# A change to a kernel

A Trainium2 kernel in Tile for eight cores. Each change is traced through the code before it is run; then its result is given, and at the end why.

## The inputs

From the reference program:

~~~python
kernel_name = 'mk_rec_standalone_d1_rec_r8_ec5f32'
_drawn_inputs = setup_float32
def setup_float32(seed: int=0):
    np.random.seed(seed)
    _w = jnp.asarray
    def _rec_inputs():
        import jax
        import jax.numpy as jnp
        _rk = jax.random.key(0)
        r_x0 = jax.random.bernoulli(jax.random.fold_in(_rk, 1), 1e-05, (1024, 12500)).astype(jnp.float32)
        r_x1 = jax.random.bernoulli(jax.random.fold_in(_rk, 2), 2e-05, (1024, 6250)).astype(jnp.float32)
        r_x2 = jax.random.bernoulli(jax.random.fold_in(_rk, 3), 5e-05, (1024, 2500)).astype(jnp.float32)
        r_x3 = jax.random.bernoulli(jax.random.fold_in(_rk, 4), 0.0001, (1024, 1250)).astype(jnp.float32)
        r_x4 = jax.random.bernoulli(jax.random.fold_in(_rk, 5), 0.0002, (1024, 625)).astype(jnp.float32)
        r_x5 = jax.random.bernoulli(jax.random.fold_in(_rk, 6), 0.0005, (1024, 250)).astype(jnp.float32)
        r_x6 = jax.random.bernoulli(jax.random.fold_in(_rk, 7), 0.001, (1024, 1000)).astype(jnp.float32)
        r_x7 = jax.random.bernoulli(jax.random.fold_in(_rk, 8), 0.002, (1024, 500)).astype(jnp.float32)
        r_x8 = jax.random.bernoulli(jax.random.fold_in(_rk, 9), 0.005, (1024, 200)).astype(jnp.float32)
        r_x9 = jax.random.bernoulli(jax.random.fold_in(_rk, 10), 0.01, (1024, 100)).astype(jnp.float32)
        return (r_x0, r_x1, r_x2, r_x3, r_x4, r_x5, r_x6, r_x7, r_x8, r_x9)
    r_x0, r_x1, r_x2, r_x3, r_x4, r_x5, r_x6, r_x7, r_x8, r_x9 = _rec_inputs()
    def _L0_rec_setup():
        import jax, jax.numpy as jnp
        import numpy as np
        VOCABS = [12500, 6250, 2500, 1250, 625, 250, 1000, 500, 200, 100]
        BATCH = 1024
        EMB_DIM = 64
        key = jax.random.key(0)
        inp = {}
        for i, v in enumerate(VOCABS):
            key, k_idx, k_w = jax.random.split(key, 3)
            idx = jax.random.randint(k_idx, (BATCH,), 0, v)
            inp[f'x{i}'] = jax.nn.one_hot(idx, v, dtype=jnp.float32)
            inp[f'w{i}'] = jax.random.normal(k_w, (v, EMB_DIM), dtype=jnp.float32) * 0.05
        return inp
    _L0_rec_all = _L0_rec_setup()
    _L0_rec_in = {k: v for k, v in _L0_rec_all.items() if k in ('w0', 'w1', 'w2', 'w3', 'w4', 'w5', 'w6', 'w7', 'w8', 'w9')}
    del _L0_rec_all
    return {'r_x0': r_x0, 'r_x1': r_x1, 'r_x2': r_x2, 'r_x3': r_x3, 'r_x4': r_x4, 'r_x5': r_x5, 'r_x6': r_x6, 'r_x7': r_x7, 'r_x8': r_x8, 'r_x9': r_x9, 'L0_rec_w0': _L0_rec_in['w0'], 'L0_rec_w1': _L0_rec_in['w1'], 'L0_rec_w2': _L0_rec_in['w2'], 'L0_rec_w3': _L0_rec_in['w3'], 'L0_rec_w4': _L0_rec_in['w4'], 'L0_rec_w5': _L0_rec_in['w5'], 'L0_rec_w6': _L0_rec_in['w6'], 'L0_rec_w7': _L0_rec_in['w7'], 'L0_rec_w8': _L0_rec_in['w8'], 'L0_rec_w9': _L0_rec_in['w9']}
def setup_float32(seed=0):
    import zlib
    import numpy as np
    out = dict(_drawn_inputs(seed))
    spreads = {}
    factors = {}
    for name, (base, spread) in spreads.items():
        noise = np.random.default_rng([zlib.crc32(name.encode()), seed]).standard_normal(out[name].shape)
        drawn = base * np.exp(spread * noise) if base else spread * noise
        out[name] = jnp.asarray(drawn.astype(out[name].dtype))
    for name, factor in factors.items():
        out[name] = (out[name] * factor).astype(out[name].dtype)
    return out
def setup_inputs():
    return {k: jnp.asarray(v).astype(jnp.bfloat16) for k, v in setup_float32(0).items()}
~~~

## The kernel

This version passes the check below. Lines that stand in the diff are not repeated here, as marked.

~~~python
# ... lines 1 to 4 stand in the diff
BF = mybir.dt.bfloat16
F32 = mybir.dt.float32
U32 = mybir.dt.uint32
ET = mybir.EngineType
ACTF = mybir.ActivationFunctionType
ALU = mybir.AluOpType
# ... lines 11 to 334 stand in the diff
~~~

## The check

Each version is built for the chip and then run in the instruction-level simulator with its race detector on. The run must end, and the outputs must be finite and agree with the reference within bounds. A version can fail by a data race, a semaphore race, a deadlock, NaN or inf, wrong values, a read of memory that it has not written, or a refusal by the build. The simulator fills memory that was never written with NaN and refuses most reads of bytes that still belong to an earlier tile. Tile gives a tile its slot at its first write; tiles of one tag take their slots in the order in which the code first writes them, while other ready work may be reordered; a deadlock over slots is found when the kernel is built. The race detector takes semaphore waits and drains, with what follows from them, as order. Queue order serves between TensorE's matmuls and transposes, except in the row-tile case below; on another engine it does not order a compute instruction's write after an earlier compute instruction's read, whatever the distance. It also counts as data races, when nothing orders them, two engines on one PSUM bank and 32-partition quadrant, reads included; two matmuls from different row tiles of one tiling mode into one bank and quadrant; and two Pool instructions in which different Q7 cores both read or both write the same 16 partitions, the cores being counted from each operand's start partition. A wait on an engine's compute instruction covers its earlier compute instructions. Most reads of SBUF or PSUM bytes last written under another tensor's name are refused, padding included.

## Change 1, to the kernel above

~~~diff
--- before.py
+++ after.py
@@ -1,4 +1,3 @@
-import math
 import numpy as np
 from concourse import bass, mybir
 from concourse.libnrt import PhysicalAddress, get_dma_mask_from_physical, logical_to_physical_core_id
@@ -11,324 +10,419 @@
 V = [12500, 6250, 2500, 1250, 625, 250, 1000, 500, 200, 100]
 NH = 8
 XW = 896
-WID = [896, 832]
-NJ = [14, 13]
-SEGS = [
-    [(0, 0, 5), (320, 5, 5), (640, 10, 4)],
-    [(0, 0, 5), (320, 5, 5), (640, 10, 1), (704, 11, 1), (768, 12, 1)],
-]
-TSEG = [
-    [(0, 0, 5, 1, 5), (160, 5, 5, 1, 5), (320, 10, 4, 1, 4)],
-    [(0, 0, 5, 1, 5), (160, 5, 5, 1, 5), (320, 10, 3, 32, 1)],
-]
+NXT = 4
+NPS = 3
+END = 1000
 def input_shard_spec():
     return {}
-def entries(rank, half):
-    every = [0, 1, 2] if half == 0 else [0, 1, 2, 3, 4]
-    one = {
-        1: (0, 0, 828, 0, 4, 828),
-        2: (0, 3312, 828, 0, 4, 828),
-        3: (0, 6624, 829, 0, 4, 829),
-        0: (0, 9940, 640, 0, 4, 640),
-        4: (1, 0, 781, 0, 4, 781),
-        5: (1, 3122, 782, 0, 4, 782),
-    }
-    if rank in one:
-        return [one[rank] + (0, every)]
-    if half == 0:
-        return [(2, 0, 620, 0, 4, 640, 0, [0, 1]), (6, 0, 248, 0, 4, 256, 640, [2])]
-    return [
-        (3, 0, 310, 0, 4, 320, 0, [0]),
-        (4, 0, 310, 0, 2, 315, 320, [1]),
-        (7, 0, 240, 2, 2, 260, 320, [1]),
-        (5, 0, 62, 0, 4, 64, 640, [2]),
-        (8, 0, 50, 0, 4, 50, 704, [3]),
-        (9, 0, 50, 0, 2, 50, 768, [4]),
-    ]
-def block_of(rank, h):
-    return h if rank < 6 else (h // 2 + 4 * (rank - 6))
-def pads(rank, half):
-    per_group = []
+class Part:
+    def __init__(self, table, off, g0, starts, width, lo=0, hi=None):
+        self.t, self.off, self.g0, self.starts, self.width = table, off, g0, starts, width
+        self.lo, self.hi = lo, hi
+def plan(rank):
+    if rank == 0:
+        segs = [(0, 5), (320, 5)]
+        parts = [(0, 0, 0, [9940 + 640 * g for g in range(4)], 640)]
+    elif rank <= 5:
+        segs = [(0, 4), (256, 4), (512, 5)]
+        base, wd, t = {1: (0, 828, 0), 2: (3312, 828, 0), 3: (6624, 829, 0), 4: (0, 782, 1), 5: (3122, 782, 1)}[rank]
+        parts = [(t, 0, 0, [base + wd * g for g in range(4)], wd)]
+    elif rank == 6:
+        segs = [(0, 5), (320, 5), (640, 4)]
+        parts = [
+            (2, 0, 0, [0, 620, 1240, 1860], 640),
+            (7, 640, 0, [0, 248], 256),
+            (5, 640, 2, [0], 256),
+        ]
+    else:
+        segs = [(0, 5), (320, 5), (640, 4)]
+        parts = [
+            (3, 0, 0, [0, 310, 620, 930], 320),
+            (4, 320, 0, [0, 310], 320),
+            (8, 320, 2, [0], 256),
+            (9, 320, 3, [0], 100),
+            (6, 640, 0, [0, 248, 496, 744], 256),
+        ]
+    return segs, parts
+SLOTS = {
+    6: [(2, [(0, 0, 128), (1, 0, 128)]), (5, [(2, 64, 32)]), (7, [(2, 0, 64)])],
+    7: [(3, [(0, 0, 128)]), (4, [(1, 0, 64)]), (6, [(2, 0, 128)]), (8, [(1, 64, 32)]), (9, [(1, 96, 32)])],
+}
+SENDS = {6: [(0, 1, 192), (1, 1, 384), (2, 1, 512)], 7: [(0, 2, 256), (2, 1, 448), (3, 2, 576)]}
+def x_loads(rank, h):
+    segs, parts = plan(rank)
+    out = []
+    for t, off, g0, starts, wd in parts:
+        stride = starts[1] - starts[0] if len(starts) > 1 else 0
+        groups = [(g0, starts, wd)]
+        if h == NH - 1 and starts[-1] + wd > V[t]:
+            groups = [(g0, starts[:-1], wd)] if len(starts) > 1 else []
+            groups.append((g0 + len(starts) - 1, starts[-1:], V[t] - starts[-1]))
+        for gg, ss, ww in groups:
+            mine = [i for i, (c, n) in enumerate(segs) if c < off + ww and off < c + 64 * n]
+            cuts = [mine]
+            if h in (0, NH - 1) and len(mine) > 1:
+                cuts = [[i] for i in mine]
+            for cut in cuts:
+                a = max(off, segs[cut[0]][0])
+                c, n = segs[cut[-1]]
+                b = min(off + ww, c + 64 * n)
+                out.append((cut, t, a, gg, len(ss), stride, ss[0] + a - off, b - a))
+    return out
+def x_pads(rank, h):
+    segs, _ = plan(rank)
+    width = segs[-1][0] + 64 * segs[-1][1]
+    holes = []
     for g in range(4):
-        cov = sorted((e[6], e[6] + e[5]) for e in entries(rank, half) if e[3] <= g < e[3] + e[4])
-        at, holes = 0, []
-        for a, b in cov + [(WID[half], WID[half])]:
+        cov = sorted((a, a + wd) for _, _, a, gg, ng, _, _, wd in x_loads(rank, h) if gg <= g < gg + ng)
+        at = 0
+        for a, b in cov + [(width, width)]:
             if a > at:
-                holes.append((at, a))
+                holes.append([g, 1, at, a])
             at = max(at, b)
-        per_group.append(holes)
-    holes = sorted({iv for p in per_group for iv in p})
-    merged = []
-    for a, b in holes:
-        if merged and a <= merged[-1][1]:
-            merged[-1][1] = max(b, merged[-1][1])
-        else:
-            merged.append([a, b])
-    return [(0, 128, a, b) for a, b in merged]
-def pads_first(rank, half):
-    es = entries(rank, half)
-    return any(e[5] % 2 or e[4] < 4 for e in es)
-def w_loads(rank, half):
-    out = []
-    for t, r0, s, g0, ng, wd, off, segs in entries(rank, half):
-        for si in segs:
-            col, j0, nj = SEGS[half][si]
-            lo = col - off
-            run, segw = 2 * nj, 64 * nj
-            n = min(wd - lo, segw)
-            if n <= 0:
+    if {(a, b) for _, _, a, b in holes} and all((0, 1) and sum(1 for q in holes if q[2:] == p[2:]) == 4 for p in holes):
+        return [[0, 4, a, b] for a, b in sorted({(a, b) for _, _, a, b in holes})]
+    return holes
+def w_plan(rank):
+    segs, parts = plan(rank)
+    loads, clears, zeroed = [], [], set()
+    for t, off, g0, starts, wd in parts:
+        for si, (c, n) in enumerate(segs):
+            if not (c < off + wd and off < c + 64 * n):
                 continue
-            whole = [g for g in range(ng) if r0 + g * s + lo + segw <= V[t]]
-            assert whole == list(range(len(whole)))
-            nw = len(whole)
-            if nw:
-                out.append((t, j0, nj, 32 * g0, 32 * nw, (r0 + lo) * 64, [[s * 64, nw], [run * 64, 32], [1, run * 64]], run * 64))
-            for g in range(nw, ng):
-                full, rem = n // run, n % run
-                base = (r0 + g * s + lo) * 64
-                if full:
-                    out.append((t, j0, nj, 32 * (g0 + g), full, base, [[run * 64, full], [1, run * 64]], run * 64))
-                if rem:
-                    out.append((t, j0, nj, 32 * (g0 + g) + full, 1, base + full * run * 64, [[rem * 64, 1], [1, rem * 64]], rem * 64))
-    return out
-def masks(rank):
-    m = np.ones((128, 8), np.float32)
-    if rank < 6:
-        m[:, 4] = 0.0
-    else:
-        for g in range(3):
-            m[32 * g + 30 : 32 * g + 32, 0] = 0.0
-            m[32 * g + 31, 1] = 0.0
-            m[32 * g + 31, 2] = 0.0
-            m[32 * g + 31, 5] = 0.0
-        m[31, 3] = 0.0
-        m[64:, 3] = 0.0
-        m[:64, 4] = 0.0
-        m[88:90, 4] = 0.0
-    m[:, 6] = m[:, 3] + m[:, 4]
-    return m
+            run, lo = 2 * n, c - off
+            need = min(wd - lo, 64 * n)
+            full = [g for g, s in enumerate(starts) if s + lo + 64 * n <= V[t]]
+            other = [g for g in range(len(starts)) if g not in full]
+            if len(starts) < 4 or need < 64 * n and t >= 2:
+                zeroed.add(si)
+            if full:
+                d = starts[1] - starts[0] if len(starts) > 1 else 0
+                loads.append((si, 32 * (g0 + full[0]), 32 * len(full), t, starts[full[0]] + lo, run, d, len(full), 32))
+            for g in other:
+                zeroed.add(si)
+                rows = V[t] - starts[g] - lo
+                if rows >= run:
+                    loads.append((si, 32 * (g0 + g), rows // run, t, starts[g] + lo, run, 0, 1, rows // run))
+                if rows % run:
+                    loads.append((si, 32 * (g0 + g) + rows // run, 1, t, starts[g] + lo + rows // run * run, rows % run, 0, 1, 1))
+            for g in range(1, len(starts)):
+                dup = min(starts[g - 1] + wd, V[t]) - starts[g] - lo
+                if dup > 0:
+                    np_, rem = divmod(dup, run)
+                    assert rem == 0 and np_ <= 2
+                    clears.append((32 * (g0 + g), np_, si, run))
+    if rank == 5:
+        clears.append((0, 1, 0, 6))
+    return loads, clears, zeroed
+def phys_of(logical, node):
+    return PhysicalAddress.from_phys(logical_to_physical_core_id(logical, node, trn_type="TRN2"), node_id=node)
+class Track:
+    def __init__(self, engines, sems):
+        self.e, self.s = engines, sems
+        self.n = {k: 0 for k in engines}
+        self.seen = {k: {} for k in engines}
+        self.wr, self.rd = {}, {}
+    def wait(self, eng, token, **kw):
+        sem, val, name = token
+        if self.seen[eng].get(name, 0) < val:
+            self.e[eng].wait_ge(sem, val, **kw)
+            self.seen[eng][name] = val
+    def mark(self, key, token):
+        self.wr.setdefault(key, []).append(token)
+    def need(self, eng, reads, writes, strict=False):
+        toks = []
+        for k in reads:
+            toks += self.wr.get(k, [])
+        for k in writes:
+            toks += [t for t in self.wr.get(k, []) + self.rd.get(k, []) if strict or t[2] != eng]
+        best = {}
+        for t in toks:
+            if t[2] == eng == "pe":
+                continue
+            if t[1] > best.get(t[2], (None, 0, None))[1]:
+                best[t[2]] = t
+        for t in best.values():
+            self.wait(eng, t)
+    def op(self, eng, fn, reads=(), writes=(), more=False):
+        self.need(eng, reads, writes)
+        inst = fn()
+        self.n[eng] += 1
+        inst.then_inc(self.s[eng], 1)
+        tok = (self.s[eng], self.n[eng], eng)
+        for k in writes:
+            if more:
+                self.wr.setdefault(k, []).append(tok)
+            else:
+                self.wr[k] = [tok]
+                self.rd[k] = []
+        for k in reads:
+            self.rd.setdefault(k, []).append(tok)
+        return tok
+    def close(self):
+        for k, e in self.e.items():
+            left = END - self.n[k]
+            assert left > 0
+            e.drain().then_inc(self.s[k], left)
 def kernel(tc, ins, outs):
     nc = tc.nc
     xs = [ins[f"r_x{i}"] for i in range(10)]
     ws = [ins[f"L0_rec_w{i}"] for i in range(10)]
     out = outs[0]
-    mask_dram = nc.inline_tensor(np.stack([masks(r) for r in range(8)]), name="seg_masks")
-    eye = np.zeros((128, 256), np.float32)
-    eye[:, :128] = np.eye(128)
-    eye[:, 128:] = -0.5 * np.eye(128)
-    eye_dram = nc.inline_tensor(eye.astype(mybir.dt.np(BF)), name="eyes")
+    eye_dram = nc.inline_tensor(np.eye(128).astype(mybir.dt.np(BF)), name="eyes")
     def dram(t, offset, pattern):
         return bass.AP(t.tensor if hasattr(t, "tensor") else t, offset, pattern)
     import contextlib
     with contextlib.ExitStack() as st:
         pool = st.enter_context(tc.sbuf_pool(name="sb", bufs=1))
-        work = st.enter_context(tc.sbuf_pool(name="work", bufs=3))
-        pe_ps = st.enter_context(tc.psum_pool(name="pe_ps", bufs=2))
-        pr_ps = st.enter_context(tc.psum_pool(name="pr_ps", bufs=2))
+        pps = st.enter_context(tc.psum_pool(name="pps", bufs=1))
         x = [pool.tile([128, 4 * XW], BF, name=f"x{h}") for h in range(NH)]
-        w = [pool.tile([128, NJ[i] * 128], BF, name=f"w{i}") for i in range(2)]
-        w1 = pool.tile([128, 2, 640], BF, name="wmask")
-        wam = pool.tile([128, 1152], BF, name="wam")
-        w2 = [pool.tile([128, NJ[i] * 128], BF, name=f"wsq{i}") for i in range(2)]
-        msk = pool.tile([128, 8], F32, name="msk")
-        eyeb = pool.tile([128, 256], BF, name="eyeb")
-        stg = [pool.tile([128, 8 * 128], BF, name=f"stg{b}") for b in range(8)]
-        ot = [pool.tile([128, 704], BF, name=f"ot{b}") for b in range(8)]
+        w = pool.tile([128, 14 * 128], BF, name="w")
+        w2 = pool.tile([128, 14 * 128], BF, name="wsq")
+        xt = [pool.tile([128, 14 * 128], F32, name=f"xt{i}") for i in range(NXT)]
+        x2 = [pool.tile([128, 14 * 256], BF, name=f"xsq{i}") for i in range(NXT)]
+        eye = pool.tile([128, 128], BF, name="eye")
+        raw = [pool.tile([128, 384], BF, name=f"raw{b}") for b in range(NH)]
+        stg = [pool.tile([128, 896], BF, name=f"stg{b}") for b in range(NH)]
+        ot = [pool.tile([128, 704], BF, name=f"ot{b}") for b in range(NH)]
+        tq = [pool.tile([128, 192], F32, name=f"tq{i}") for i in range(2)]
+        ps = [pps.tile([128, 1024], F32, name=f"ps{i}") for i in range(NPS)]
+        red = [pps.tile([128, 512], F32, name=f"red{i}") for i in range(2)]
+        E = {"sp": nc.sync, "act": nc.scalar, "pool": nc.gpsimd, "dve": nc.vector, "pe": nc.tensor}
+        S = {k: tc.alloc_semaphore(f"s_{k}", fresh=True) for k in E}
         sx = [tc.alloc_semaphore(f"sx{h}", fresh=True) for h in range(NH)]
-        sw = [tc.alloc_semaphore(f"sw{i}", fresh=True) for i in range(2)]
-        sz = tc.alloc_semaphore("sz", fresh=True)
-        xinc = [16, 96]
-        nwl = [max(len(w_loads(r, i)) for r in range(8)) for i in range(2)]
-        NPAD = 8
-        done = {}
-        for h in range(NH):
-            done[(sx[h], xinc[h % 2] + NPAD if h % 2 else 32 + NPAD)] = [x[h][:]]
-        WA = 16 * (nwl[0] + 1)
-        WB = 16 * nwl[1] + 1
-        done[(sw[0], WA + 1)] = [w[0][:], msk[:]]
-        done[(sw[1], WB)] = [w[1][:]]
-        done[(sz, 2)] = []
-        engines = [nc.sync, nc.scalar, nc.gpsimd, nc.vector]
-        with tc.tile_critical(name="loads", done=done):
-            nc.gpsimd.memset(w[0][:].bitcast(U32), 0).then_inc(sz, 1)
-            nc.gpsimd.memset(w[1][:].bitcast(U32), 0).then_inc(sz, 1)
-            for arm in nc.switch_core_id(engines=engines, n=256):
+        sxx = {(h, s): tc.alloc_semaphore(f"sx{h}_{s}", fresh=True) for h in (0, NH - 1) for s in range(3)}
+        sw = [tc.alloc_semaphore(f"sw{s}", fresh=True) for s in range(3)]
+        swp = [tc.alloc_semaphore(f"swp{s}", fresh=True) for s in range(3)]
+        se = tc.alloc_semaphore("se", fresh=True)
+        ssend = tc.alloc_semaphore("ssend", fresh=True)
+        srecv = [tc.alloc_semaphore(f"srecv{b}", fresh=True) for b in range(NH)]
+        everything = [t[:] for t in [*x, w, w2, *xt, *x2, eye, *raw, *stg, *tq, *ps, *red]]
+        done = {(S[k], END): list(everything) for k in E}
+        with tc.tile_critical(name="all", done=done):
+            for arm in nc.switch_core_id(engines=list(E.values()), n=256):
                 rank = arm.logical % 8
-                def pad_memsets(h, eng):
-                    n = 0
-                    x3 = x[h][:].rearrange("p (k c) -> p k c", k=4)
-                    for p0, np_, a, b in pads(rank, h % 2):
+                T = Track(E, S)
+                segs, _ = plan(rank)
+                ns = len(segs)
+                j0s = [sum(n for _, n in segs[:i]) for i in range(ns)]
+                slots = SLOTS.get(rank, [(None, [(i, 0, 128) for i in range(ns)])])
+                nsl = len(slots)
+                loads, clears, zeroed = w_plan(rank)
+                wcount = [[0, 0, 0], [0, 0, 0]]
+                def wcols(si, rows):
+                    a = j0s[si] * 128
+                    return slice(a, a + rows * 64)
+                for si in sorted(zeroed):
+                    sl = wcols(si, 2 * segs[si][1])
+                    T.op("pool", lambda: nc.gpsimd.memset(w[:, sl].bitcast(U32), 0), writes=[("w", si)])
+                def load_w(l, eng):
+                    si, p0, np_, t, row, rows, d, ng, nr = l
+                    T.need(eng, [], [("w", si)] if si in zeroed else [], strict=True)
+                    T.e[eng].dma_start(
+                        out=w[p0 : p0 + np_, wcols(si, rows)],
+                        in_=dram(ws[t], row * 64, [[d * 64, ng], [rows * 64, nr], [1, rows * 64]]),
+                    ).then_inc((swp if eng == "pool" else sw)[si], 16)
+                    wcount[eng == "pool"][si] += 16
+                split = min(len(loads), 4)
+                for l in loads[:split]:
+                    load_w(l, "act")
+                def pad(h, eng):
+                    for g, ng, a, b in x_pads(rank, h):
+                        p0, np_ = 32 * g, 32 * ng
                         if a % 2:
-                            eng.memset(x3[p0 : p0 + np_, :, a : a + 1], 0.0).then_inc(sx[h], 1)
-                            n += 1
+                            v = x[h][:].rearrange("p (k c) -> p k c", k=4)[p0 : p0 + np_, :, a : a + 1]
+                            T.op(eng, lambda: T.e[eng].memset(v, 0.0), writes=[("xp", h)], more=True)
                             a += 1
                         if b > a:
-                            assert b % 2 == 0
-                            x32 = x[h][:].bitcast(U32).rearrange("p (k c) -> p k c", k=4)
-                            eng.memset(x32[p0 : p0 + np_, :, a // 2 : b // 2], 0).then_inc(sx[h], 1)
-                            n += 1
-                    assert n <= NPAD, n
-                    if n < NPAD:
-                        eng.sem_inc(sx[h], NPAD - n)
-                def x_load(h, eng):
-                    blk = block_of(rank, h)
-                    es = entries(rank, h % 2)
+                            v = x[h][:].bitcast(U32).rearrange("p (k c) -> p k c", k=4)[p0 : p0 + np_, :, a // 2 : b // 2]
+                            T.op(eng, lambda: T.e[eng].memset(v, 0), writes=[("xp", h)], more=True)
+                def load_x(h):
+                    T.need("sp", [("xp", h)], [])
+                    total = {}
                     x3 = x[h][:].rearrange("p (k c) -> p k c", k=4)
-                    if pads_first(rank, h % 2):
-                        eng.wait_ge(sx[h], NPAD)
-                    for t, r0, s, g0, ng, wd, off, _ in es:
-                        eng.dma_start(
-                            out=x3[32 * g0 : 32 * (g0 + ng), :, off : off + wd],
-                            in_=dram(xs[t], blk * 128 * V[t] + r0, [[s, ng], [V[t], 128], [1, wd]]),
-                        ).then_inc(sx[h], 16)
-                    want = 96 if h % 2 else 32
-                    if 16 * len(es) < want:
-                        eng.sem_inc(sx[h], want - 16 * len(es))
-                def w_load(half, eng):
-                    ls = w_loads(rank, half)
-                    if half == 1 and rank < 6:
-                        ls = [l for l in ls if l[1] >= 10]
-                    for t, j0, nj, p0, np_, off, pat, n in ls:
-                        eng.dma_start(out=w[half][p0 : p0 + np_, j0 * 128 : j0 * 128 + n], in_=dram(ws[t], off, pat)).then_inc(sw[half], 16)
-                    if len(ls) < nwl[half]:
-                        eng.sem_inc(sw[half], 16 * (nwl[half] - len(ls)))
+                    for cut, t, a, g0, ng, d, c, wd in x_loads(rank, h):
+                        sem, name = (sxx[h, cut[0]], f"sx{h}_{cut[0]}") if h in (0, NH - 1) else (sx[h], f"sx{h}")
+                        nc.sync.dma_start(
+                            out=x3[32 * g0 : 32 * (g0 + ng), :, a : a + wd],
+                            in_=dram(xs[t], h * 128 * V[t] + c, [[d, ng], [V[t], 128], [1, wd]]),
+                        ).then_inc(sem, 16)
+                        old = total.get(name, (sem, 0, set()))
+                        total[name] = (sem, old[1] + 16, old[2] | set(cut))
+                    for name, (sem, n, cut) in total.items():
+                        for s in cut:
+                            T.wr[("x", h, s)] = [(sem, n, name)] + T.wr.get(("xp", h), [])
                 for h in range(NH):
-                    pad_memsets(h, nc.vector if h < 2 else nc.gpsimd)
-                x_load(0, nc.sync)
-                nc.scalar.dma_start(out=msk[:], in_=dram(mask_dram, rank * 1024, [[8, 128], [1, 8]])).then_inc(sw[0], 16)
-                nc.scalar.wait_ge(sz, 2)
-                w_load(0, nc.scalar)
-                x_load(1, nc.sync)
-                nc.sync.wait_ge(sz, 2)
-                w_load(1, nc.sync)
-                nc.gpsimd.wait_ge(sw[0], WA)
-                if rank == 5:
-                    nc.gpsimd.memset(w[0][0:1, 0:128], 0.0).then_inc(sw[0], 1)
-                    nc.gpsimd.wait_ge(sw[0], WA + 1)
+                    pad(h, "dve")
+                    load_x(h)
+                    if h == 0:
+                        for l in loads[split:]:
+                            load_w(l, "pool")
+                if rank == 0:
+                    nc.scalar.dma_start(out=eye[:], in_=eye_dram[:, :]).then_inc(se, 16)
+                    T.wr["eye"] = [(se, 16, "se")]
+                for si in range(ns):
+                    T.wr[("w", si)] = [(sw[si], wcount[0][si], f"sw{si}"), (swp[si], wcount[1][si], f"swp{si}")]
+                for p0, np_, si, rows in clears:
+                    T.op("dve", lambda: nc.vector.memset(w[p0 : p0 + np_, wcols(si, rows)], 0.0), writes=[("w", si)], more=True)
+                for si in range(ns):
+                    sl = wcols(si, 2 * segs[si][1])
+                    T.op("act", lambda: nc.scalar.activation(out=w2[:, sl], in_=w[:, sl], func=ACTF.Square), reads=[("w", si)], writes=[("w2", si)])
+                def transpose(h, s):
+                    c, n = segs[s]
+                    src = x[h][:].bitcast(F32).rearrange("p (k c) -> p k c", k=4)[:, :, c // 2 : c // 2 + 32 * n]
+                    src = src.rearrange("p k (r j) -> p j k r", r=32)
+                    dst = xt[h % NXT][:, j0s[s] * 128 : (j0s[s] + n) * 128]
+                    T.op("dve", lambda: nc.vector.transpose(out=dst, in_=src), reads=[("x", h, s)], writes=[("xt", h % NXT, s)])
+                def square(h, s, eng, a, b, part):
+                    lo = j0s[s] * 256
+                    o = x2[h % NXT][:, lo + a : lo + b]
+                    i = xt[h % NXT][:].bitcast(BF)[:, lo + a : lo + b]
+                    fn = {
+                        "act": lambda: nc.scalar.activation(out=o, in_=i, func=ACTF.Square),
+                        "dve": lambda: nc.vector.tensor_tensor(out=o, in0=i, in1=i, op=ALU.mult),
+                        "pool": lambda: nc.gpsimd.tensor_tensor(out=o, in0=i, in1=i, op=ALU.mult),
+                    }[eng]
+                    T.op(eng, fn, reads=[("xt", h % NXT, s)], writes=[("x2", h % NXT, s, part)])
+                def view(t, s):
+                    return t.rearrange("p (j r two) -> p j r two", two=2, r=128)
+                def products(h):
+                    p = ps[h % NPS]
+                    xv = view(xt[h % NXT][:].bitcast(BF), 0)
+                    for i, (_, pieces) in enumerate(slots):
+                        o = p[:, 512 - 64 * (nsl - i) : 512 - 64 * (nsl - i) + 64]
+                        total = sum(2 * segs[s][1] for s, _, _ in pieces)
+                        at = 0
+                        for s, p0, np_ in pieces:
+                            def go():
+                                nonlocal at
+                                for j in range(j0s[s], j0s[s] + segs[s][1]):
+                                    for par in range(2):
+                                        m = nc.tensor.matmul(
+                                            o,
+                                            lhsT=xv[p0 : p0 + np_, j, :, par],
+                                            rhs=w[p0 : p0 + np_, j * 128 + par * 64 : j * 128 + par * 64 + 64],
+                                            start=at == 0,
+                                            stop=at == total - 1,
+                                        )
+                                        at += 1
+                                return m
+                            T.op("pe", go, reads=[("xt", h % NXT, s), ("w", s)], writes=[("ps", h % NPS)], more=at > 0 or i > 0)
+                def squares(h, order):
+                    p = ps[h % NPS]
+                    xv = view(x2[h % NXT][:], 0)
+                    total = sum(2 * n for _, n in segs)
+                    at = 0
+                    for s in order:
+                        def go():
+                            nonlocal at
+                            for j in range(j0s[s], j0s[s] + segs[s][1]):
+                                for par in range(2):
+                                    m = nc.tensor.matmul(
+                                        p[:, 512:576],
+                                        lhsT=xv[:, j, :, par],
+                                        rhs=w2[:, j * 128 + par * 64 : j * 128 + par * 64 + 64],
+                                        start=at == 0,
+                                        stop=at == total - 1,
+                                    )
+                                    at += 1
+                            return m
+                        T.op(
+                            "pe", go,
+                            reads=[("x2", h % NXT, s, q) for q in range(2)] + [("w2", s)],
+                            writes=[("ps", h % NPS)], more=True,
+                        )
+                def finish_step(h):
+                    n = 64 * (nsl + 1)
+                    src = ps[h % NPS][:, 576 - n : 576]
+                    if rank == 0:
+                        T.op("act", lambda: nc.scalar.activation(out=stg[h][:, 0:128], in_=src, func=ACTF.Copy), reads=[("ps", h % NPS)], writes=[("stg", h)])
+                    else:
+                        T.op("act", lambda: nc.scalar.activation(out=raw[h][:, 0:n], in_=src, func=ACTF.Copy), reads=[("ps", h % NPS)], writes=[("raw", h)])
+                root = phys_of(arm.logical - rank, arm.node_id_4)
+                def mask_from(phys):
+                    return get_dma_mask_from_physical(phys % 128, root.phys)
+                def ndma(r):
+                    return bin(mask_from(phys_of(arm.logical - rank + r, arm.node_id_4).phys)).count("1")
+                nsent = 0
+                def send(h):
+                    nonlocal nsent
+                    T.need("pool", [("raw", h)], [])
+                    mask = mask_from(int(arm))
+                    def go(o, i):
+                        nonlocal nsent
+                        nc.gpsimd.remote_dma(o, i, srecv[h], ssend, root.pnc, root.rid, mask)
+                        nsent += bin(mask).count("1")
+                    if rank < 6:
+                        go(stg[h][:, rank * 128 : rank * 128 + 128], raw[h][:, 0:128])
+                    else:
+                        for s0, n, col in SENDS[rank]:
+                            go(ot[h][:, col : col + 64 * n], raw[h][:, 64 * s0 : 64 * (s0 + n)])
+                        q = 768 + 64 * (rank - 6)
+                        go(stg[h][:, q : q + 64], raw[h][:, 64 * nsl : 64 * nsl + 64])
+                def reduce_block(b):
+                    R, t = red[b % 2], tq[b % 2]
+                    sg, o = stg[b], ot[b]
+                    T.need("pe", [("stg", b), "eye"], [("red", b % 2)])
+                    total = sum(ndma(r) * (1 if r < 6 else 1 + len(SENDS[r])) for r in range(1, 8))
+                    nc.tensor.wait_ge(srecv[b], total, synchronizes=[nc.tensor.lower_ap(sg[:]), nc.tensor.lower_ap(o[:])])
+                    def acc(c0, n, srcs):
+                        for i, m in enumerate(srcs):
+                            r = nc.tensor.matmul(R[:, c0 : c0 + n], lhsT=eye[:], rhs=m, start=i == 0, stop=i == len(srcs) - 1)
+                        return r
+                    def go():
+                        acc(0, 128, [sg[:, 128 * r : 128 * r + 128] for r in range(4)])
+                        acc(128, 128, [sg[:, 128 * r : 128 * r + 128] for r in (4, 5)])
+                        acc(320, 64, [sg[:, 768:832], sg[:, 832:896]])
+                        return acc(256, 64, [o[:, 192 + 64 * i : 256 + 64 * i] for i in range(8)])
+                    T.op("pe", go, writes=[("red", b % 2)])
+                    T.op("dve", lambda: nc.vector.tensor_reduce(
+                        out=t[:, 0:128], in_=R[:, 0:384].rearrange("p (c e) -> p e c", c=3), op=ALU.add, axis=mybir.AxisListType.X,
+                    ), reads=[("red", b % 2)], writes=[("tq", b % 2)])
+                    T.op("act", lambda: nc.scalar.activation(
+                        out=o[:, 64:192].rearrange("p (c e) -> p c e", c=2),
+                        in_=R[:, 0:256].rearrange("p (c e) -> p c e", c=2)[:, :, 0:64], func=ACTF.Copy,
+                    ), reads=[("red", b % 2)], writes=[("oe", b)])
+                    T.op("dve", lambda: nc.vector.scalar_tensor_tensor(
+                        out=t[:, 128:192], in0=t[:, 0:64], scalar=0.5, in1=t[:, 0:64], op0=ALU.mult, op1=ALU.mult,
+                    ), reads=[("tq", b % 2)], writes=[("tq2", b % 2)])
+                    tok = T.op("dve", lambda: nc.vector.scalar_tensor_tensor(
+                        out=o[:, 0:64], in0=t[:, 64:128], scalar=-0.5, in1=t[:, 128:192], op0=ALU.mult, op1=ALU.add,
+                    ), reads=[("tq2", b % 2), ("oe", b)], writes=[("of", b)])
+                    done.setdefault((S["dve"], tok[1]), [])
+                    if not done[(S["dve"], tok[1])]:
+                        done[(S["dve"], tok[1])] = [ot[b][:]]
+                for h in range(NH):
+                    last = h == NH - 1
+                    cut = {0: 768, 6: 1024, 7: 1024}.get(rank, 768)
+                    width = [256 * n for _, n in segs]
+                    transpose(h, 0)
+                    square(h, 0, "pool", 0, min(cut, width[0]), 0)
+                    transpose(h, 1)
+                    square(h, 0, "dve", cut, width[0], 1)
+                    square(h, 1, "act", 0, width[1], 0)
+                    if ns == 3:
+                        transpose(h, 2)
+                        square(h, 2, "act", 0, width[2], 0)
+                    if h:
+                        finish_step(h - 1)
+                        if rank:
+                            send(h - 1)
+                    products(h)
+                    squares(h, [1, 0, 2][:ns] if ns == 3 else [1, 0])
+                    if rank == 0 and h >= 4:
+                        reduce_block(h - 4)
+                finish_step(NH - 1)
+                if rank:
+                    send(NH - 1)
+                    nc.gpsimd.wait_ge(ssend, nsent)
                 else:
-                    nc.gpsimd.sem_inc(sw[0], 1)
-                if rank < 6:
-                    nc.gpsimd.tensor_copy(out=w[1][:, 0:1280].bitcast(U32), in_=w[0][:, 0:1280].bitcast(U32)).then_inc(sw[1], 1)
-                else:
-                    nc.gpsimd.sem_inc(sw[1], 1)
-                for h in range(2, NH):
-                    x_load(h, nc.sync)
-        nc.sync.dma_start(out=eyeb[:], in_=eye_dram[:, :])
-        def mask_mul(o, i, c):
-            nc.vector.tensor_scalar(out=o, in0=i, scalar1=msk[:, c : c + 1], scalar2=None, op0=ALU.mult)
-        mask_mul(wam[:, 0:640], w[0][:, 640:1280], 0)
-        mask_mul(wam[:, 640:1152], w[0][:, 1280:1792], 1)
-        nc.scalar.activation(out=w2[0][:, 0:640], in_=w[0][:, 0:640], func=ACTF.Square)
-        nc.scalar.activation(out=w2[0][:, 640:1792], in_=wam[:], func=ACTF.Square)
-        mask_mul(w1[:, 0, :], w[1][:, 640:1280], 3)
-        mask_mul(w1[:, 1, :], w[1][:, 640:1280], 4)
-        mask_mul(w[1][:, 0:640], w[1][:, 0:640], 2)
-        mask_mul(w[1][:, 1280:1408], w[1][:, 1280:1408], 5)
-        nc.scalar.activation(out=w2[1][:, 0:640], in_=w[1][:, 0:640], func=ACTF.Square)
-        nc.scalar.activation(out=w2[1][:, 640:1280], in_=w[1][:, 640:1280], func=ACTF.Square, scale=msk[:, 6:7])
-        nc.scalar.activation(out=w2[1][:, 1280:1664], in_=w[1][:, 1280:1664], func=ACTF.Square)
-        cc = st.enter_context(
-            tc.collective(replica_groups=[list(range(8))], shared_outs=[t[:] for t in stg + ot], sems=8)
-        )
-        def send(arm, b, o, i):
-            rank = arm.logical % 8
-            tgt = PhysicalAddress.from_phys(logical_to_physical_core_id(arm.logical - rank, arm.node_id_4, trn_type="TRN2"), node_id=arm.node_id_4)
-            mask = get_dma_mask_from_physical(int(arm) % 128, tgt.phys)
-            cc.remote_dma(o, i, remote_sem=cc.sems[b], pid=tgt.pnc, routing_id=tgt.rid, dma_engine_mask=mask)
-        def reduce_block(b):
-            for arm in tc.SwitchCoreId([ET.Pool, ET.PE, ET.Activation, ET.DVE, ET.SP], n=256):
-                if arm.logical % 8:
-                    continue
-                cc.wait_inc(cc.sems[b], 128, acquire=[stg[b][:], ot[b][:]])
-                rp = pr_ps.tile([128, 256], F32, name="red")
-                sg = stg[b][:].rearrange("p (c two e) -> p c two e", two=2, e=64)
-                o = ot[b]
-                def acc(col, moving, lhs):
-                    for i, m in enumerate(moving):
-                        nc.tensor.matmul(rp[:, col : col + 64], lhsT=lhs, rhs=m, start=i == 0, stop=i == len(moving) - 1)
-                I, NI = eyeb[:, :128], eyeb[:, 128:]
-                acc(64, [sg[:, c, 0, :] for c in range(4)], I)
-                acc(128, [sg[:, c, 0, :] for c in (4, 5)], I)
-                acc(0, [sg[:, c, 0, :] for c in range(8)], I)
-                acc(192, [sg[:, c, 1, :] for c in range(8)], NI)
-                nc.scalar.activation(out=o[:, 64:192], in_=rp[:, 64:192], func=ACTF.Copy)
-                t2 = work.tile([128, 64], F32, name="t2")
-                nc.scalar.activation(out=t2[:], in_=rp[:, 0:64], func=ACTF.Square, scale=math.sqrt(0.5))
-                nc.vector.tensor_tensor(out=o[:, 0:64], in0=t2[:], in1=rp[:, 192:256], op=ALU.add)
-                for k in range(4):
+                    for b in range(NH - 4, NH):
+                        reduce_block(b)
+                T.close()
+        for arm in tc.SwitchCoreId([ET.SP], n=256):
+            if arm.logical % 8 == 0:
+                for b in range(NH):
                     nc.sync.dma_start(
-                        out=dram(out, (128 * b + k) * 704, [[4 * 704, 32], [1, 704]]), in_=o[32 * k : 32 * k + 32, :]
+                        out=dram(out, 128 * b * 704, [[704, 4], [4 * 704, 32], [1, 704]]), in_=ot[b][:]
                     )
-        for h in range(NH):
-            half = h % 2
-            nj = NJ[half]
-            x32 = x[h][:].bitcast(F32).rearrange("p (k c) -> p k c", k=4)
-            xt = work.tile([128, 14 * 128], F32, name="xt")
-            x2t = work.tile([128, 14 * 256], BF, name="x2t")
-            xtb = xt[:].bitcast(BF)
-            for c0, j0, n, js, rs in TSEG[half]:
-                src = x32[:, :, c0 : c0 + 32 * n]
-                if rs == 1:
-                    src = src.rearrange("p k (j r) -> p j k r", r=32)
-                else:
-                    src = src.rearrange("p k (r j) -> p j k r", r=32)
-                nc.vector.transpose(out=xt[:, j0 * 128 : (j0 + n) * 128], in_=src)
-                if j0 == 0:
-                    nc.vector.tensor_tensor(out=x2t[:, 0:512], in0=xtb[:, 0:512], in1=xtb[:, 0:512], op=ALU.mult)
-                    nc.gpsimd.tensor_tensor(out=x2t[:, 512:1280], in0=xtb[:, 512:1280], in1=xtb[:, 512:1280], op=ALU.mult)
-                else:
-                    a, b = j0 * 256, (j0 + n) * 256
-                    nc.scalar.activation(out=x2t[:, a:b], in_=xtb[:, a:b], func=ACTF.Square)
-            xv = xtb[:, : nj * 256].rearrange("p (j r two) -> p j r two", two=2, r=128)
-            x2v = x2t[:, : nj * 256].rearrange("p (j r two) -> p j r two", two=2, r=128)
-            ps = pe_ps.tile([128, 384], F32, name="ps")
-            qs = pe_ps.tile([128, 64], F32, name="qs")
-            def grp(o, xsrc, js, wsel):
-                todo = [(j, par) for j in js for par in range(2)]
-                for i, (j, par) in enumerate(todo):
-                    nc.tensor.matmul(o, lhsT=xsrc[:, j, :, par], rhs=wsel(j, par), start=i == 0, stop=i == len(todo) - 1)
-            wb = lambda j, par: w[half][:, j * 128 + par * 64 : j * 128 + par * 64 + 64]
-            wq = lambda j, par: w2[half][:, j * 128 + par * 64 : j * 128 + par * 64 + 64]
-            if half == 0:
-                wam_of = lambda j, par: wam[:, (j - 5) * 128 + par * 64 : (j - 5) * 128 + par * 64 + 64]
-                grp(ps[:, 0:64], xv, range(0, 10), lambda j, par: wb(j, par) if j < 5 else wam_of(j, par))
-                grp(ps[:, 64:128], xv, range(10, 14), wam_of)
-                ns = 2
-            else:
-                wa = lambda i: (lambda j, par: w1[:, i, (j - 5) * 128 + par * 64 : (j - 5) * 128 + par * 64 + 64])
-                grp(ps[:, 0:64], xv, range(0, 5), wb)
-                grp(ps[:, 64:128], xv, range(5, 10), wa(0))
-                grp(ps[:, 192:256], xv, range(5, 10), wa(1))
-                grp(ps[:, 128:192], xv, [10], wb)
-                grp(ps[:, 256:320], xv, [11], wb)
-                grp(ps[:, 320:384], xv, [12], wb)
-                ns = 6
-            grp(qs[:], x2v, range(nj), wq)
-            raw = work.tile([128, 384], BF, name="raw")
-            sq = work.tile([128, 128], BF, name="sq")
-            with nc.allow_low_precision("partial sums travel in bf16"):
-                nc.vector.tensor_reduce(
-                    out=sq[:, 0:64], in_=ps[:, : ns * 64].rearrange("p (s e) -> p e s", s=ns), op=ALU.add, axis=mybir.AxisListType.X
-                )
-            nc.scalar.activation(out=sq[:, 64:128], in_=qs[:], func=ACTF.Copy)
-            nc.scalar.activation(out=raw[:, : ns * 64], in_=ps[:, : ns * 64], func=ACTF.Copy)
-            for arm in tc.SwitchCoreId([ET.Pool], n=256):
-                rank = arm.logical % 8
-                b = block_of(rank, h)
-                if rank < 6:
-                    send(arm, b, stg[b][:, rank * 128 : rank * 128 + 128], sq[:])
-                elif half == 0:
-                    send(arm, b, stg[b][:, 768:896], sq[:])
-                    send(arm, b, ot[b][:, 192:256], raw[:, 0:64])
-                    send(arm, b, ot[b][:, 448:512], raw[:, 64:128])
-                else:
-                    send(arm, b, stg[b][:, 896:1024], sq[:])
-                    send(arm, b, ot[b][:, 256:448], raw[:, 0:192])
-                    send(arm, b, ot[b][:, 512:704], raw[:, 192:384])
-            if h in (3, 5):
-                reduce_block({3: 0, 5: 1}[h])
-            if h == 6:
-                reduce_block(4)
-            if h == 7:
-                for b in (5, 2, 6, 3, 7):
-                    reduce_block(b)
~~~

### Trace

1. The diff, in its order.
 - Header: `math` goes; `NXT = 4`, `NPS = 3` and `END = 1000` arrive; `WID`, `NJ` and `TSEG` go.
 - `entries`, `pads`, `w_loads` and `masks` become `plan`, `x_loads`, `x_pads` and `w_plan`, with `SLOTS` and `SENDS` as per-rank tables.
 - `class Track` keeps manual semaphore bookkeeping for five engines.
 - Tiles: `x`, `w`, `w2`, `xt`, `x2`, `eye`, `raw`, `stg`, `ot`, `tq` in SBUF; `ps` (3) and `red` (2) in PSUM. One `tile_critical` covers the whole kernel.
 - Compute: `transpose`, `square`, `products` (partial-row matmuls), `squares`, `finish_step`.
 - Communication: `remote_dma` on `srecv[h]` and `ssend`; the collective and `cc.wait_inc` go. `reduce_block` and the output store are rewritten.

2. Space. Each `ps` tile is 1024 × 4 = 4096 bytes, two banks, and three of them take six. Each `red` is 2048 bytes, one bank, and there are two. The total is eight banks of eight. SBUF in bytes: `x` 57344, `w` and `w2` 14336 together, `xt` 28672, `x2` 28672, `eye` 256, `raw` 6144, `stg` 14336, `ot` 11264, `tq` 1536. That is about 159 KiB, far below the limit.

3. What `Track` orders. `need` collects writer tokens for reads, and writer and reader tokens for writes. A read therefore never waits on another engine's read. For writes, tokens with `t[2] == eng` are dropped unless `strict` is set, and `if t[2] == eng == "pe": continue` drops every PE-on-PE wait. Three questions follow: same-engine write after read, reads of one PSUM bank by two engines, and row tiles on PE.

4. Same-engine write after read on DVE. On rank 0, `square(0, 0, "dve", 768, 1280, 1)` reads `xt[0]`, and `transpose(4, 0)` writes it on DVE with the DVE token dropped. Is it ordered? The later `square(1, 0, "dve", ...)` has `reads=[("xt", 1, 0)]`, whose writer token belongs to DVE. Reads keep own-engine tokens, so DVE waits on `s_dve` for `transpose(1, 0)`. That instruction stands after the h=0 square, and a wait on an engine's compute instruction covers its earlier compute instructions. The order exists well before h=4.

5. The `tq` tiles likewise. Block 2's `tensor_reduce` overwrites `tq[0]`, last read by block 0's second `scalar_tensor_tensor`. Block 1's first `scalar_tensor_tensor` waits on block 1's `tensor_reduce`, issued after that read. Covered.

6. `ps` reuse. `products(3)` writes `ps[0]`. Its key carries the ACT read by `finish_step(0)`, issued at h=1, and PE has already waited on `s_act` past that read in `squares(2)`, for the ACT square of h=2. That wait comes before the first slice to be rewritten, and PE stays behind it. `products` ends at column 512 in the first bank, and `squares` uses 512:576 in the second. The ACT read of both banks waits for the last PE token. No suspicion remains here.

7. Weights. For zeroed segments, `load_w` calls `need(..., strict=True)`, so a DMA waits for the Pool memset. Afterwards `T.wr[("w", si)]` holds both DMA semaphores at full counts. Rank 6, table 7, starts [0, 248], width 256: the overlap is 8 columns and the run is 2 × 4 = 8 rows, so one partition at 32 is cleared. This agrees with the `divmod` assertion, and `("w", s)` in the reads of the matmuls in `products` sees the clear's token.

8. Row tiles in `products`. The operands are `xv[p0 : p0 + np_, ...]` and `w[p0 : p0 + np_, ...]`, so the start partition selects the row tile, as the Trainium skill's page on TensorE says (a row position must match where the operands start, at 0/32/64/96). For rank 7, `nsl` = 5 and the slots run 3, 4, 6, 8, 9. Slot 8 is `(1, 64, 32)` with columns 512 - 128 = 384 to 448. Slot 9 is `(1, 96, 32)` with columns 448 to 512. Both fall in bank 0 of `ps[h % 3]`, and with 128 columns of `lhsT` both write all four quadrants.

9. Is anything between those two groups? Slot 9's `T.op("pe", ...)` reads `("xt", h % NXT, 1)` and `("w", 1)`, both already waited on by slot 8, so `seen` suppresses any wait. The write key yields only PE tokens, which are dropped. The last 32-row matmul at row 64 is directly followed by a 32-row matmul at row 96 into the same bank and quadrants. Disjoint columns do not help: the Trainium skill's PSUM page says two TensorE writes from different row tiles of one tiling mode into one bank and quadrant collide. The check counts exactly this as a race, and it holds for every h from 0 to 7 on rank 7. Rank 6's slots 5 and 7 use 32 and 64 rows, which are different modes, so that pair is not the case named.

10. `reduce_block` on rank 0. PE fills `red[b % 2]`, one bank. Then `T.op("dve", ... tensor_reduce(... in_=R[:, 0:384] ...), reads=[("red", b % 2)]` and `T.op("act", ... in_=R[:, 0:256] ...), reads=[("red", b % 2)], writes=[("oe", b)]`. Both wait for the same PE token. Does ACT wait for DVE? Its read key holds only the PE token, and `("oe", b)` is empty. Does DVE wait for ACT before the reduction? It writes `("tq", b % 2)`, which ACT never touches. The wait on `("oe", b)` comes only at the final `scalar_tensor_tensor`, after both reads. DVE and ACT therefore read all four quadrants of one bank with no order. The skill's PSUM page reports read against read between these engines as a collision too. This repeats for eight blocks.

11. Remaining places. The receive count sums `ndma(r)` times one message for ranks 1 to 5, and times four for ranks 6 and 7; each sends three slot pieces and one square piece, so the count agrees with `send`. Rank 0's own `stg[b][:, 0:128]` is ordered by `T.need("pe", [("stg", b), "eye"], ...)`. `stg` columns 128 to 896 and `ot` columns 192 to 704 are filled by the senders: rank 6 covers 192:256 and 384:448 and 512:576, and rank 7 covers 256:384 and 448:512 and 576:704. The output store reads `ot[b]` after `done[(S["dve"], tok[1])]`. Sources for `acc(256, ...)` are columns 192 to 704, eight pieces. No value error appears. How the builder treats `done` being extended inside the block is not in the printed lines.

12. Weighing. Two unordered PSUM accesses stand in the code on every schedule: rank 7's row tiles 64 and 96 into one bank, met from the first step, and rank 0's DVE and ACT reads of one `red` bank, met later. Neither has a closing wait. The forecast is a data race report, with the rank 7 matmuls the likeliest first and the `red` reads behind them.

Verdict before the run: it fails with a data race (chance of passing: 4 in 100).

### Result

The version failed with a data race.

~~~text
concourse.bass_interp.WorkerRaceCondition: Worker process crashed during simulation: 8 (exit code 1)
Worker 8 raised bass_rust.PsumBankConflict: PSUM bank conflict (core 7): PE WRITE(ps0_145) and the earlier PE WRITE(ps0_145) both use PSUM bank 0, partitions 0-31, and nothing orders them: the earlier instruction is PE instruction #38 and engine PE is only synchronized with PE instructions through #0. PSUM collision: two Tensor Engine matmuls from different row tiles (stationary operands at SBUF partitions 64 and 96, tiling mode 32x128) write the same PSUM bank quadrant (partitions 0-127 and 0-127) without ordering. The PE array runs different row tiles of one tiling mode concurrently; on trn2 [cut]
Prior Instruction I-1146 :  PE Matmult out=[dt.float32@ps0_145_set+384:[[1024, 128], [1, 64]]] in=[dt.bfloat16@w_108_set+115904:[[1792, 32], [1, 64]], dt.bfloat16@xt0_110_set+231681:[[3584, 32], [2, 128]]] start_tensor_calc=False stop_tensor_calc=True tile_size=(32, 128) tile_position=(64, 0)  update:S[s_pe]++1 layer=timed_kernel
Current Instruction I-1147 :  PE Matmult out=[dt.float32@ps0_145_set+448:[[1024, 128], [1, 64]]] in=[dt.bfloat16@w_108_set+172672:[[1792, 32], [1, 64]], dt.bfloat16@xt0_110_set+345344:[[3584, 32], [2, 128]]] start_tensor_calc=True stop_tensor_calc=False tile_size=(32, 128) tile_position=(96, 0)  layer=timed_kernel
Prior Instruction Traceback:
File "kernel.py", line 411, in kernel
products(h)
File "kernel.py", line 310, in products
T.op("pe", go, reads=[("xt", h % NXT, s), ("w", s)], writes=[("ps", h % NPS)], more=at > 0 or i > 0)
File "kernel.py", line 149, in op
inst = fn()
File "kernel.py", line 301, in go
m = nc.tensor.matmul(
Current Instruction 
~~~

## Trying a fix

Step 9 found it: on core 7, I-1146 (column 384, row tile 64) and I-1147 (column 448, row tile 96) write ps0_145 bank 0 in mode 32x128; PE was synchronized only through #0. A PE wait must separate them. Step 10's unordered `red` reads need one too.

~~~diff
--- before.py
+++ after.py
@@ -295,4 +295,6 @@
                         at = 0
                         for s, p0, np_ in pieces:
+                            if p0 == 96:
+                                T.wait("pe", (S["pe"], T.n["pe"], "pe"))
                             def go():
                                 nonlocal at
@@ -383,5 +385,5 @@
                         out=o[:, 64:192].rearrange("p (c e) -> p c e", c=2),
                         in_=R[:, 0:256].rearrange("p (c e) -> p c e", c=2)[:, :, 0:64], func=ACTF.Copy,
-                    ), reads=[("red", b % 2)], writes=[("oe", b)])
+                    ), reads=[("red", b % 2), ("tq", b % 2)], writes=[("oe", b)])
                     T.op("dve", lambda: nc.vector.scalar_tensor_tensor(
                         out=t[:, 128:192], in0=t[:, 0:64], scalar=0.5, in1=t[:, 0:64], op0=ALU.mult, op1=ALU.mult,
~~~

The new wait counts slot 8's last matmul before slot 9 starts. The `tq` token makes ACT wait for DVE's reduction before it reads the same `red` bank, and PE already waits for both readers. Both waits name instructions issued earlier, so no cycle arises, and no space is added. The remaining risk lies in what the early stop hid: the remote counts on `srecv` and `ssend`, and the `done` entries added inside the block. Chance of passing: 77 in 100.

The patched version passed the check.

The pass confirms the row-tile wait. The patched version was not run on a chip. The `("tq", b % 2)` token orders the `red` reads by the code, but no run tested it alone. Both cure, giving up two overlaps. "A PE wait must separate them" is too strong: full-height operands over copies of the weights that are zero outside the table's rows, or another bank, would serve; the `red` wait is ACT's. `if p0 == 96:` fits the present `SLOTS`; if they change, a wait is needed wherever two matmuls of one tiling mode on different row tiles share a bank and quadrant with only queue order between them.

## Why change 1 failed

The check's own text and the PSUM page give the rule: matmuls from different row tiles of one tiling mode may not write one PSUM bank and quadrant unordered. Before the change `lhsT=xsrc[:, j, :, par]` spanned all 128 rows, with `wam` and `w1` masking the weights, so no row tiles met. The fault is real on a chip: that page reports error 1004 for such writes at four or more fp32 columns, and these have 64.

The trace in hindsight. Step 9 decided it, with step 8's slot arithmetic.

Step 2 is false: "`w` and `w2` 14336 together" should be 7168, since each is 1792 bf16, 3584 bytes. "about 159 KiB" should be 155392 bytes, 151.75 KiB. The conclusion on space stands. Step 1's "One `tile_critical` covers the whole kernel" is too wide: the output store stands after it, under `tc.SwitchCoreId([ET.SP], n=256)`. In step 9 the waits on `("xt", h % NXT, 1)` and `("w", 1)` are issued for slot 4, which reads the same segment before slot 8; the step's conclusion stands.

Step 10's second fault, DVE and ACT reading one `red` bank, was never reported by a run, since the first fault came earlier. It holds by the code, and the patched version orders the two reads.

Step 11's doubt about `done` being extended inside the block is settled only so far as this: the patched version keeps those lines and passes, and its receive and send counts passed with them.

To carry over. When a change slices matmul operands by partition, list each matmul's start partition, height and output bank, and look for any two matmuls of one tiling mode on different row tiles, next to each other or not, that share a bank and quadrant with nothing but PE queue order between them.
